# A change to a kernel

A Trainium2 kernel in raw Bass. Each change is traced through the code before it is run; then its result is given, and at the end why.

## The inputs

The reference program's inputs, by name, type and shape:

~~~text
L0_attn_x: float32 [1, 2048, 256]
L0_attn_W_qkv: float32 [2048, 256]
L0_attn_W_z: float32 [1024, 256]
L0_attn_W_b: float32 [16, 256]
L0_attn_W_a: float32 [16, 256]
L0_attn_W_out: float32 [256, 1024]
L0_attn_conv_w: float32 [2048, 1, 4]
L0_attn_dt_bias: float32 [16]
L0_attn_A_log: float32 [16]
L0_attn_norm_weight: float32 [64]
L0_ffn_norm_w: float32 [256]
L0_ffn_router_w: float32 [32, 256]
L0_ffn_w1: float32 [32, 256, 256]
L0_ffn_w2: float32 [32, 128, 256]
L0_ffn_sg: float32 [256, 256]
L0_ffn_su: float32 [256, 256]
L0_ffn_sd: float32 [256, 256]
~~~

## The kernel

This version passes the check below. Parts that the changes do not touch are left out, as marked.

~~~python
from contextlib import ExitStack
import concourse.bass as bass
from concourse import mybir
F32 = mybir.dt.float32
I32 = mybir.dt.int32
U32 = mybir.dt.uint32
ACT = mybir.ActivationFunctionType
ALU = mybir.AluOpType
X = mybir.AxisListType.X
P = 128
T, DIM = 2048, 256
KD = DIM // P
NB = T // P
NP = NB // 2
NK, NV, DH = 8, 16, 64
C = 64
KT = NK // 2
H = C // 2
TAPS = 4
QKV = 2 * NK * DH + NV * DH
ZD = NV * DH
UT = ZD // P
W2 = 2 * P
WX = W2 + TAPS - 1
RP = min(P, NB * NV)
RG = NB * NV // RP
E, I, TOPK = 32, 128, 4
EV = E + 2
UNIT = KD * 2 * I + DIM
STRIDE = T + P
WIDE = DIM + 2
TILES = TOPK * T // P + E - 1
SLOTS = 8
LN_EPS, EPS = 1e-5, 1e-6
MAGIC = 0x5F3759DF
POOL_STEPS = 22
EL = 5 + 2 * (H - 1)
ITEMS = [("shared", b) for b in range(NB)] + [("tile", j) for j in range(TILES)]
def weave(*threads):
    spots = [((k + 0.5) / len(t), n, k, item) for n, t in enumerate(threads) for k, item in enumerate(t)]
    return [s[3] for s in sorted(spots, key=lambda s: s[:3])]
def tiles_of(first, count):
    out = []
    for gg in range(first, first + count):
        out += [("proj", 2 * gg), ("mul", 2 * gg)]
        if gg > first:
            out += [("tap", gg - 1), ("silu", gg - 1)]
        out += [("proj", 2 * gg + 1), ("mul", 2 * gg + 1)]
    gg = first + count - 1
    return out + [("tap", gg), ("silu", gg)]
def chain_of(b):
    out = []
    for n in (2 * b, 2 * b + 1):
        out += [("ks", n), ("sd", n)]
        if n + 1 < 2 * NB:
            out += [("kqs", n + 1), ("ebload", n + 2)]
        out += [("r", n), ("u", n), ("ue", n), ("up", n), ("ku", n), ("su", n), ("au", n), ("oe", n)]
    return out
def tail_of(b):
    return [("osq", b), ("z", b, 0), ("nin", b), ("zs", b, 0), ("npow", b), ("z", b, 1), ("zs", b, 1), ("yn", b), ("yt", b, 0),
            ("yg", b, 0), ("yt", b, 1), ("yg", b, 1), ("op", b), ("x2", b), ("lnp", b), ("xin", b + 1), ("xn", b), ("rmp", b),
            ("hh", b), ("ht", b), ("rt", b), ("mx", b), ("ex", b), ("base", b), ("tk", b), ("rank", b), ("slot", b), ("send", b),
            ("blank", b + 2)]
def schedule():
    out = [("xload", 0), ("dload", 0), ("dload", 1), ("ebload", 0)]
    for p in range(NP + 2):
        q = p - 1
        built = 0 <= q < NP
        first = []
        if built:
            solve = [("nl", q)] + [("el", q, j) for j in range(H - 1)]
            first = weave(solve, tiles_of(8 * q + 4, 4) + [("vt", 2 * q), ("vx", 2 * q)])
            first += [("xt", q), ("pm", q), ("pe", q), ("tm", q), ("tc", q)]
            if q == 0:
                first += [("kqs", 0), ("ebload", 1)]
        chain, end = 2 * p - 3, 2 * p - 4
        out += weave(*(t for t in (first, chain_of(chain) if 0 <= chain < NB else [],
                                   tail_of(end) if 0 <= end < NB else []) if t))
        second = []
        if p < NP:
            second = [("xload", p + 1)] if p + 1 < NP else []
            second += tiles_of(8 * p, 4) + [("ss", p), ("kt", p, 0), ("ssq", p), ("rpow", p), ("kt", p, 1)]
            second += [("kn", p, 0), ("kn", p, 1), ("kb", p, 0), ("ke", p, 0), ("kb", p, 1), ("ke", p, 1)]
            for s in range(2):
                second += [("scan", 2 * p + s), ("kk", p, s), ("nt", p, s)]
            second += [("dload", 2 * p + 2), ("dload", 2 * p + 3), ("lx", p)]
        if built:
            second += [("vt", 2 * q + 1), ("vx", 2 * q + 1)]
        chain, end = 2 * p - 2, 2 * p - 3
        closing = tail_of(end) if 0 <= end < NB else []
        if p == NP + 1:
            closing = []
            step = 0
            for item in tail_of(end):
                closing.append(item)
                if item[0] in ("x2", "xn", "rt", "ex", "tk", "rank", "slot", "send") and step < NB - 3:
                    closing.append(("experts", step))
                    step += 1
            closing += [("lists", 0), ("experts", step), ("rows", 0), ("experts", step + 1), ("table", 0)]
            closing += [("experts", n) for n in range(step + 2, len(ITEMS) + 2)]
        out += weave(*(t for t in (second, chain_of(chain) if 0 <= chain < NB else [], closing) if t))
        if p == NP:
            out += [("early", 0)]
        if p == NP + 1:
            pass
    return out
SCHEDULE = schedule()
class Chain:
    def __init__(self, engine, sem):
        self.engine, self.sem, self.count = engine, sem, 0
    def done(self, instruction):
        self.count += 1
        instruction.then_inc(self.sem, 1)
        self.engine.wait_ge(self.sem, self.count)
def wait(engine, sem, value):
    if value > 0:
        engine.wait_ge(sem, value)
def gated_delta_moe(nc, x, w_qkv, w_z, w_ab, w_out, conv_w, dt_bias, a_log, head_w, ffn_w, w_router, w12, out):
    ctx = ExitStack()
    with ctx:
        def sem(name):
            return ctx.enter_context(nc.semaphore(name))
        def sb(name, *dims, dt=F32):
            t = ctx.enter_context(nc.sbuf_tensor(name, [P] + list(dims), dt))
            return t[(slice(None),) * (len(dims) + 1)]
        def region(name, size):
            whole, used = sb(name, size), [0]
            def carve(*dims):
                n = 1
                for d in dims:
                    n *= d
                a = whole[:, used[0]:used[0] + n]
                used[0] += n
                assert used[0] <= size, (name, used[0])
                names = "abcde"[:len(dims)]
                return a.rearrange(f"p ({' '.join(names)}) -> p {' '.join(names)}", **dict(zip(names, dims))) if len(dims) > 1 else a
            def rewind(at=0):
                used[0] = at
            def here():
                return used[0]
            return whole, carve, rewind, here
        base = nc.dram_tensor("base", (T, DIM), F32).ap()
        slotted = nc.dram_tensor("slotted", (E * STRIDE + P, WIDE), F32).ap()
        picked = nc.dram_tensor("picked", (TOPK * T, DIM), F32).ap()
        xtd = nc.dram_tensor("xtd", (KD, P, T + TAPS - 1), F32).ap()
        htd = nc.dram_tensor("htd", (KD, P, T), F32).ap()
        tab = nc.dram_tensor("tab", (4, NB * NV, P), F32).ap()
# ... lines 148 to 151 left out
        lx = carve(C, 2 * NV)
        nl = carve(H, H)
        tl = carve(H, H)
        tmp = carve(256)
# ... lines 156 to 161 left out
        at = carve(4, NV, C)
# ... lines 163 to 185 left out
        xt2 = hold(3, KD, WX)
# ... lines 187 to 213 left out
        before_me = sb("before_me", P)
        ones = sb("ones", P)
        parind = sb("parind", 2)
        kbm = sb("kbm", 2)
        notfirst = sb("notfirst", 1)
        zero3 = sb("zero3", TAPS - 1)
        mhalf = sb("mhalf", 16)
        beta, nbeta, dec = sb("beta", NB, NV), sb("nbeta", NB, NV), sb("dec", NB, NV)
        ec = sb("ec", NB, 2, KT, 2)
        bl = sb("bl", 2, NP, H)
        cw = sb("cw", QKV // P, TAPS)
        fw = sb("fw", DIM)
        wr = sb("wr", KD, E)
        hw = sb("hw", 1)
        rin = sb("rin", 32)
        rn = sb("rn", 4, 32)
        nrm = sb("nrm", 4, NV)
        small = sb("small", 24, 16)
        xin = sb("xin", DIM)
# ... lines 233 to 243 left out
        blank = sb("blank", WIDE)
# ... lines 245 to 248 left out
        ps = [ctx.enter_context(nc.psum_tensor(f"ps{n}", [P, 512], F32)) for n in range(8)]
        banks = [t[:, :] for t in ps]
        W = banks[0:3]
        W3, OA, OB, UA, UB = banks[3:8]
        O, U = (OA, OB), (UA, UB)
        s_in, s_w, s_pool, s_vch = (sem(n) for n in ("inputs_loaded", "weights_loaded", "pool_steps", "vector_steps"))
        s_xt = [sem(f"xt_loaded_{k}") for k in range(3)]
# ... lines 256 to 258 left out
        s_y = [sem(f"tile_rows_sent_{k}") for k in range(SLOTS)]
        s_f = [sem(f"picked_in_{k}") for k in range(4)]
        s_o = [sem(f"out_stored_{k}") for k in range(2)]
        s_acc = [sem(f"base_in_{k}") for k in range(2)]
        s_hts = [sem(f"hts_in_{k}") for k in range(2)]
        S = {n: sem(n) for n in (
            "consts", "xc_out", "xsq_out", "xn_out", "xt_t", "xt_out", "xt_stored", "ab_mm", "beta_tanh", "sp_in", "sp_exp", "sp_ln",
            "alog_exp", "gate_out", "sum_mm", "sum_exp", "tab_in", "tab_t", "tab_out", "tab_stored", "bl_in", "wo_out",
            "proj_mm", "mul_out", "tap", "silu_out", "sqr_out", "ss_mm", "ssq_out", "rn_out", "kt_mm", "kn_out", "kb_mm", "ke_out",
            "scan_out", "kk_mm", "at_out", "lx_out", "el", "xt_turned", "pm_mm", "pe_out", "tm_mm", "te_out", "vt_mm", "vx_out",
            "eb_in", "kqs_out", "ks_mm", "sd_out", "r_out", "u_mm", "ue_out", "up_out", "ku_mm", "s_out", "au_mm", "o_out",
            "osq_out", "nin_out", "npow_out", "yn_out", "z_mm", "zs_out", "yt_mm", "yg_out", "op_mm", "x_in", "x2_out", "ln_in",
            "ln_pow", "rms_in", "rms_pow", "h_out", "base_out", "base_stored", "h_t", "htb_in", "ht_stored", "rt_mm", "rt_in", "rt_exp",
            "hot_out", "rank_mm", "rank_in", "slot_out", "sent", "blank_sent", "rows_out", "rows_t", "table_out",
            "x_t", "ht_in", "up_mm", "silu_done", "act_out", "act_t", "act_in", "down_mm", "y_done", "fin_out")}
        def half(e):
            return slice(C * e, C * e + C)
        def bank_of(g):
            return W[(g % 8 + (0 if g % 16 >= 8 else 2)) % 3]
        def heads(ap, hp):
            return ap.rearrange("p (kt hp r) d -> p kt hp r d", kt=KT, hp=2)[:, :, hp, :, :]
        block = ctx.enter_context(nc.Block())
        @block.sync
        def _(sp):
# ... lines 283 to 288 left out
            by_rank = slotted[0:E * STRIDE, :].rearrange("(e r) w -> r e w", e=E)
            def blank_ranks(t):
                sp.wait_ge(S["blank_sent"], 16 * (t + 1))
                sp.dma_start(by_rank[t * P:(t + 1) * P, :, :],
                             blank.unsqueeze(1).broadcast_to([P, E, WIDE])).then_inc(S["blank_sent"], 16)
            sp.wait_ge(S["consts"], 2)
            sp.dma_start(slotted[E * STRIDE:E * STRIDE + P, :], blank).then_inc(S["blank_sent"], 16)
            sp.wait_ge(S["xt_out"], NB // 2)
            for k in range(KD):
                sp.dma_start(xtd[k, :, 0:TAPS - 1], zero3).then_inc(S["xt_stored"], 16)
                sp.dma_start(xtd[k, :, TAPS - 1:T + TAPS - 1], xts[:, k, :]).then_inc(S["xt_stored"], 16)
            sp.wait_ge(S["tab_out"], 4)
            sp.dma_start(tab.rearrange("q (g p) t -> p q g t", p=RP), rows8[0:RP, :, :, :]).then_inc(S["tab_stored"], 16)
            sp.wait_ge(S["tab_stored"], 16)
            for e in range(2):
                for kb in range(2):
                    at_ = C * e + H * kb
                    sp.dma_start(bl[at_:at_ + H, kb, :, :],
                                 tab[3, :, at_:at_ + H].rearrange("(p m) t -> m p t", p=NP)).then_inc(S["bl_in"], 16)
            sp.wait_ge(S["xt_stored"], 16 * 2 * KD)
            def stage(name, *ix):
                if name == "xload":
                    p, = ix
                    wait(sp, S["z_mm"], 4 * (p - 3) + 4)
                    wait(sp, S["proj_mm"], 16 * (p - 3) + 16)
                    sp.dma_start(xt2[:, p % 3, :, :], xtd[:, :, W2 * p:W2 * p + WX].rearrange("k p t -> p k t")).then_inc(s_xt[p % 3], 16)
                if name == "dload" and ix[0] < NB:
                    b, = ix
                    wait(sp, S["at_out"], 2 * (b - 2) + 2)
                    for e in range(2):
                        src = tab[0, b * NV:(b + 1) * NV, half(e)].unsqueeze(0).broadcast_to([C, NV, C])
                        sp.dma_start(decay[half(e), b % 2, :, :], src).then_inc(s_d[b % 2], 16)
                if name == "ebload" and ix[0] < 2 * NB:
                    n, = ix
                    b, e = n // 2, n % 2
                    wait(sp, S["kqs_out"], 2 * n)
                    for kind in range(2):
                        rows = tab[1 + kind, b * NV:(b + 1) * NV, half(e)].rearrange("(kt hp r) t -> hp kt r t", kt=KT, hp=2)
                        for hp in range(2):
                            for r in range(2):
                                sp.dma_start(eb[half(hp), kind, :, r, :],
                                             rows[hp, :, r, :].unsqueeze(0).broadcast_to([C, KT, C])).then_inc(S["eb_in"], 16)
                if name == "xin" and ix[0] < NB:
                    b, = ix
                    sp.wait_ge(S["x2_out"], b)
                    sp.dma_start(xin, x[b * P:(b + 1) * P, :]).then_inc(S["x_in"], 16)
                if name == "base":
                    b, = ix
                    sp.wait_ge(S["base_out"], b + 1)
                    sp.dma_start(base[b * P:(b + 1) * P, :], row[:, 2, :]).then_inc(S["base_stored"], 16)
                    sp.wait_ge(S["htb_in"], b + 1)
                    sp.dma_start(htd[:, :, b * P:(b + 1) * P].rearrange("k p t -> p k t"), htb).then_inc(S["ht_stored"], 16)
                    if b == NB - 1:
                        load_results(1, b, b + 1)
                if name == "blank" and ix[0] <= NB:
                    blank_ranks(ix[0])
                if name == "early":
                    sp.wait_ge(S["te_out"], 2 * NP)
                    sp.wait_ge(S["vt_mm"], 2 * NB)
                    sp.wait_ge(S["at_out"], 2 * NB)
                    load_experts(0)
                if name == "oe" and ix[0] == 2 * NB - 1:
                    sp.wait_ge(S["au_mm"], 2 * NB)
                    sp.wait_ge(S["s_out"], 2 * NB)
                    load_experts(1)
                    load_results(0, 0, NB - 1)
            def load_experts(k):
                lo, hi = parts[k][0] * UNIT, parts[k][1] * UNIT
                sp.dma_start(arena[:, lo:hi], w12[:, lo:hi]).then_inc(s_ew[k], 16)
            def load_results(k, lo, hi):
                sp.wait_ge(S["base_stored"], 16 * hi)
                sp.wait_ge(S["ht_stored"], 16 * hi)
                sp.dma_start(hts[:, :, lo * P:hi * P], htd[:, :, lo * P:hi * P].rearrange("k p t -> p k t")).then_inc(s_hts[k], 16)
                sp.dma_start(acc[:, lo:hi, :], base[lo * P:hi * P, :].rearrange("(b p) d -> p b d", p=P)).then_inc(s_acc[k], 16)
            blank_ranks(0)
            blank_ranks(1)
            for item in SCHEDULE:
                stage(*item)
            sp.wait_ge(S["table_out"], 1)
            sp.wait_ge(S["sent"], 16 * TOPK * NB)
            sp.wait_ge(S["blank_sent"], 16 * (NB + 2))
            for j in range(TILES):
                at_ = sp.value_load(table[0:1, 0, j:j + 1], min_val=0, max_val=E * STRIDE)
                wait(sp, s_y[j % SLOTS], 16 * (j // SLOTS))
                sp.dma_start(xrow[:, j % SLOTS, :], slotted[bass.ds(at_, P), :]).then_inc(s_x[j % SLOTS], 16)
            sp.wait_ge(S["down_mm"], len(ITEMS))
            for k in range(SLOTS):
                sp.wait_ge(s_y[k], 16 * ((TILES - 1 - k) // SLOTS + 1))
            rows = picked.rearrange("(b p k) d -> b p k d", k=TOPK, b=NB)
            for b in range(NB):
                wait(sp, S["fin_out"], b - 3)
                sp.dma_start(fin4[:, b % 4, :, :], rows[b]).then_inc(s_f[b % 4], 16)
            for k in range(2):
                sp.wait_ge(s_o[k], 16 * (NB // 2))
        def eliminate(engine, e, p, j):
            rows, cols = H - 1 - j, j + 1
            step = EL * p + 5 + 2 * j
            t = tmp[:, 0:rows * cols].rearrange("p (i k) -> p i k", i=rows)
            engine.wait_ge(S["el"], step)
            e.tensor_tensor(t, nl[:, j + 1:H, j:j + 1].broadcast_to([P, rows, cols]),
                            tl[:, j:j + 1, 0:cols].broadcast_to([P, rows, cols]), ALU.mult).then_inc(S["el"], 1)
            engine.wait_ge(S["el"], step + 1)
            e.tensor_tensor(tl[:, j + 1:H, 0:cols], tl[:, j + 1:H, 0:cols], t, ALU.add).then_inc(S["el"], 1)
        @block.gpsimd
        def _(pool):
            g = nc.gpsimd
            steps = [0]
            def build(ins):
                steps[0] += 1
                ins.then_inc(s_pool, 1)
                pool.wait_ge(s_pool, steps[0])
            def keep(ap, pattern, base_, mult, op=ALU.is_ge, fill=0.0):
                build(g.affine_select(out=ap, in_=ap, pattern=pattern, compare_op=op, fill=fill, base=base_, channel_multiplier=mult))
# ... lines 402 to 416 left out
            build(g.memset(parind, 1.0))
            keep(parind, [[-DH, 2]], 0, 1)
            keep(parind, [[DH, 2]], DH - 1, -1)
            build(g.memset(kbm, 0.0))
            for q in range(4):
                build(g.memset(kbm[H * q:H * q + H, q % 2:q % 2 + 1], 1.0))
            build(g.memset(delta, 0.0))
            for e in range(2):
                keep(delta.rearrange("p (h i) -> p h i", h=NV), [[0, NV], [-1, C]], -C * e, 1, ALU.not_equal, 1.0)
            build(g.memset(bl, 0.0))
            build(g.memset(mhalf, -0.5))
            build(g.memset(state, 0.0))
            build(g.iota(iota, pattern=[[1, E]], base=0, channel_multiplier=0, allow_small_or_imprecise_dtypes=True))
            build(g.memset(ones, 1.0))
            build(g.memset(before_me, 1.0))
            keep(before_me, [[1, P]], -1, -1)
            build(g.iota(expert_at, pattern=[[STRIDE, E]], base=0, channel_multiplier=0, allow_small_or_imprecise_dtypes=True))
            build(g.iota(lane[:, 0:1], pattern=[[1, 1]], base=0, channel_multiplier=1, allow_small_or_imprecise_dtypes=True))
            build(g.iota(dest, pattern=[[1, TOPK]], base=-P * TOPK, channel_multiplier=TOPK, allow_small_or_imprecise_dtypes=True))
            build(g.memset(cnt[:, 0, :], 0.0))
            build(g.memset(blank, 0.0))
            g.memset(blank[:, DIM + 1:DIM + 2], 1.0).then_inc(S["consts"], 1)
            def power(out_, in_, name):
                g.tensor_tensor(out_, in_, mhalf[:, 0:in_.shape[1]], ALU.pow).then_inc(S[name], 1)
            def stage(name, *ix):
                if name == "rpow":
                    p, = ix
                    pool.wait_ge(S["ssq_out"], p + 1)
                    wait(pool, S["yn_out"], 2 * (p - 3))
                    for k in range(2):
                        power(rn[:, p % 4, 16 * k:16 * k + 16], rin[:, 16 * k:16 * k + 16], "rn_out")
                if name == "nl":
                    p, = ix
                    pool.wait_ge(S["bl_in"], 64)
                    pool.wait_ge(S["lx_out"], p + 1)
                    wait(pool, S["tm_mm"], p)
                    wait(pool, S["xt_turned"], 2 * p)
                    at_ = EL * p
                    def scaled(k):
                        return bl[:, k, p, :].unsqueeze(2).broadcast_to([P, H, H])
                    g.tensor_tensor(nl, lx[:, 0:H, :], scaled(0), ALU.mult).then_inc(S["el"], 1)
                    g.tensor_tensor(tl, lx[:, H:C, :], scaled(1), ALU.mult).then_inc(S["el"], 1)
                    pool.wait_ge(S["el"], at_ + 2)
                    g.tensor_tensor(nl, nl, tl, ALU.add).then_inc(S["el"], 1)
                    pool.wait_ge(S["el"], at_ + 3)
                    flat = tl.rearrange("p a b -> p (a b)")
                    g.memset(flat, 0.0).then_inc(S["el"], 1)
                    pool.wait_ge(S["el"], at_ + 4)
                    g.memset(flat[:, 0:H * H:H + 1], 1.0).then_inc(S["el"], 1)
                if name == "el" and ix[1] < POOL_STEPS:
                    eliminate(pool, g, *ix)
                if name == "kqs":
                    n, = ix
                    b, e, p = n // 2, n % 2, n // 4
                    lo = C * (n % 4)
                    pool.wait_ge(S["eb_in"], 128 * (n + 1))
                    pool.wait_ge(S["ke_out"], b + 1)
                    wait(pool, S["ks_mm"], n - 1)
                    for kind in range(2):
                        to = C * (kind if e == 0 else 1 - kind)
# ... lines 477 to 479 left out
                if name == "sd":
                    n, = ix
                    pool.wait_ge(S["ks_mm"], n + 1)
                    wait(pool, S["s_out"], n)
                    pool.wait_ge(S["sum_exp"], 7)
                    g.tensor_tensor(state, state, ec[:, n // 2, n % 2, :, :].unsqueeze(3).broadcast_to([P, KT, 2, DH]),
                                    ALU.mult).then_inc(S["sd_out"], 1)
                if name == "npow":
                    b, = ix
                    pool.wait_ge(S["nin_out"], b + 1)
                    power(nrm[:, 1, :], nrm[:, 0, :], "npow_out")
                if name == "lnp":
                    b, = ix
                    pool.wait_ge(S["ln_in"], b + 1)
                    power(small[:, 18, 0:1], small[:, 19, 0:1], "ln_pow")
                if name == "rmp":
                    b, = ix
                    pool.wait_ge(S["rms_in"], b + 1)
                    power(small[:, 20, 0:1], small[:, 21, 0:1], "rms_pow")
                if name == "send":
                    b, = ix
                    pool.wait_ge(S["slot_out"], b + 1)
                    pool.wait_ge(S["blank_sent"], 16 * (b + 2))
                    for k in range(TOPK):
                        g.indirect_dma_start(out=slotted, out_offset=bass.IndirectOffsetOnAxis(ap=slots[:, k:k + 1], axis=0),
# ... lines 505 to 507 left out
            def experts(n):
                if n < 2 or ITEMS[n - 2][0] != "tile":
                    return
                j = ITEMS[n - 2][1]
                pool.wait_ge(S["y_done"], n - 1)
                to = xrow[:, j % SLOTS, DIM + 1:DIM + 2].bitcast(U32)
                g.indirect_dma_start(out=picked, out_offset=bass.IndirectOffsetOnAxis(ap=to, axis=0), in_=yrow[:, j % SLOTS, :],
                                     in_offset=None, bounds_check=TOPK * T - 1, oob_is_err=False).then_inc(s_y[j % SLOTS], 16)
# ... lines 516 to 518 left out
        def _(act):
# ... lines 520 to 548 left out
            def stage(name, *ix):
# ... lines 550 to 555 left out
                if name == "silu":
# ... lines 557 to 559 left out
                    if jj < 4:
                        wait(act, S["kqs_out"], 8 * (p - 1))
                        wait(act, S["kk_mm"], 2 * (p - 1))
                        dst = kqn[:, p % 2, 1 - jj // 2, 2 * (jj % 2):2 * (jj % 2) + 2, :]
                    else:
                        wait(act, S["vt_mm"], 4 * p)
                        dst = vraw[:, 2 * (jj - 4):2 * (jj - 3), :]
                    a.activation(dst, ca[:, gg % 2, :, :], ACT.Silu).then_inc(S["silu_out"], 1)
                    if jj < 4:
                        act.wait_ge(S["silu_out"], gg + 1)
                        wait(act, S["pm_mm"], p)
                        wait(act, S["lx_out"], p)
                        a.activation(sq[:, 2 * jj:2 * jj + 2, :], dst, ACT.Square).then_inc(S["sqr_out"], 1)
                if name == "ke":
# ... lines 574 to 577 left out
                if name == "tc":
                    p, = ix
                    turned = xt_.rearrange("p i m -> p m i")
                    act.wait_ge(S["xt_turned"], 2 * p + 2)
                    wait(act, S["u_mm"], 4 * p)
                    a.activation(tt[:, :, 0:H], turned, ACT.Copy, scale=kbm[:, 0:1])
                    for e in range(2):
                        own = slice(C * e + H, C * e + C)
                        a.activation(tt[own, :, H:C], turned[own], ACT.Copy)
                    act.wait_ge(S["tm_mm"], p + 1)
                    for k in range(2):
                        for e in range(2):
                            over = slice(C * e, C * e + H)
                            ins = a.activation(tt[over, NV * k:NV * k + NV, H:C], W[k][over, :].rearrange("p (m i) -> p m i", m=NV),
                                               ACT.Copy)
                        ins.then_inc(S["te_out"], 1)
                if name == "ue":
                    n, = ix
# ... lines 596 to 661 left out
        def _(dve):
            v = nc.vector
            done = Chain(dve, s_vch).done
            def rsqrt(y, value, tmp_, half_):
                done(v.tensor_scalar(tmp_.bitcast(I32), value.bitcast(I32), 1, None, ALU.logical_shift_right))
                done(v.tensor_scalar(y.bitcast(I32), tmp_.bitcast(I32), -1.0, float(MAGIC), ALU.mult, ALU.add))
                done(v.tensor_scalar(half_, value, -0.5, None, ALU.mult))
                for _ in range(3):
                    done(v.tensor_tensor(tmp_, y, y, ALU.mult))
                    done(v.tensor_tensor(tmp_, tmp_, half_, ALU.mult))
                    done(v.scalar_tensor_tensor(out=y, in0=tmp_, scalar=1.5, in1=y, op0=ALU.add, op1=ALU.mult))
# ... lines 673 to 675 left out
            done(v.tensor_scalar(mean, mean, 1.0 / DIM, None, ALU.mult))
            v.tensor_tensor(xc, xall, mean.unsqueeze(2).broadcast_to([P, NB, DIM]), ALU.subtract).then_inc(S["xc_out"], 1)
            dve.wait_ge(S["xsq_out"], 1)
            done(v.tensor_reduce(var, xsq.rearrange("p (b d) -> p b d", b=NB), X, ALU.add))
            done(v.tensor_scalar(var, var, 1.0 / DIM, LN_EPS, ALU.mult, ALU.add))
            rsqrt(rstd, var, t0, t1)
            v.tensor_tensor(xc, xc, rstd.unsqueeze(2).broadcast_to([P, NB, DIM]), ALU.mult).then_inc(S["xn_out"], 1)
            dve.wait_ge(S["ab_mm"], 1)
            dve.wait_ge(S["beta_tanh"], 1)
# ... lines 685 to 687 left out
            done(v.tensor_scalar(zn, za, -1.0, None, ALU.mult))
            v.tensor_tensor(zn, zn, za, ALU.min).then_inc(S["sp_in"], 1)
            done(v.tensor_scalar(beta, gb[:, 1, :, :], 0.5, 0.5, ALU.mult, ALU.add))
            v.tensor_scalar(nbeta, beta, -1.0, None, ALU.mult)
# ... lines 692 to 694 left out
            done(v.tensor_scalar(alg, alg, -1.0, None, ALU.mult))
            v.tensor_tensor(gb[:, 0, :, :], za, alg.unsqueeze(1).broadcast_to([P, NB, NV]), ALU.mult).then_inc(S["gate_out"], 1)
            dve.wait_ge(S["consts"], 1)
            dve.wait_ge(S["sum_exp"], 2)
# ... lines 699 to 712 left out
            def stage(name, *ix):
# ... lines 714 to 729 left out
                if name == "kn":
# ... lines 731 to 735 left out
                    v.tensor_tensor(ktok[:, b % 4, :, :], W[2 - 2 * s].rearrange("p (h d) -> p h d", h=NK),
                                    rn[:, p % 4, 8 * s:8 * s + 8].unsqueeze(2).broadcast_to([P, NK, DH]), ALU.mult).then_inc(S["kn_out"], 1)
                if name == "scan":
                    b, = ix
                    dve.wait_ge(s_d[b % 2], 32 * (b // 2 + 1))
                    d = decay[:, b % 2, :, :].rearrange("p h i -> p (h i)")
                    v.tensor_tensor_scan(d, d, delta, 0.0, ALU.mult, ALU.add).then_inc(S["scan_out"], 1)
                if name == "nt":
                    p, s = ix
                    b = 2 * p + s
                    dve.wait_ge(S["kk_mm"], b + 1)
                    dve.wait_ge(S["scan_out"], b + 1)
                    wait(dve, S["pm_mm"], p)
                    wait(dve, S["au_mm"], 2 * (b - 3))
                    for hp in range(2):
# ... lines 751 to 753 left out
                        v.tensor_tensor(to[:, s, :, hp, :, :], kq[:, :, 0, :].unsqueeze(2).broadcast_to([P, KT, 2, C]), d, ALU.mult)
                        v.tensor_tensor(heads(at[:, b % 4, :, :], hp), kq[:, :, 1, :].unsqueeze(2).broadcast_to([P, KT, 2, C]), d,
                                        ALU.mult).then_inc(S["at_out"], 1)
                if name == "lx":
                    p, = ix
                    dve.wait_ge(S["at_out"], 4 * p + 4)
                    wait(dve, S["tm_mm"], p)
                    wait(dve, S["te_out"], 2 * p)
                    v.transpose(lx, ntx).then_inc(S["lx_out"], 1)
                if name == "el" and ix[1] >= POOL_STEPS:
                    eliminate(dve, v, *ix)
                if name == "xt":
                    p, = ix
                    dve.wait_ge(S["el"], EL * (p + 1))
                    v.transpose(xt_, tl).then_inc(S["xt_turned"], 1)
                    v.transpose(xr, tl.rearrange("p i j -> p j i")).then_inc(S["xt_turned"], 1)
                if name == "pe":
                    p, = ix
                    dve.wait_ge(S["pm_mm"], p + 1)
                    for k in range(2):
                        v.tensor_tensor(pq[:, NV * k:NV * k + NV, :], W[1 + k].rearrange("p (m i) -> p m i", m=NV),
                                        nbeta[:, 2 * p + k, :].unsqueeze(2).broadcast_to([P, NV, H]), ALU.mult).then_inc(S["pe_out"], 1)
                if name == "vx":
                    b, = ix
                    dve.wait_ge(S["vt_mm"], 2 * b + 2)
                    for k in range(2):
                        src = W[(2, 0)[k] if b % 2 == 0 else 1 + k].rearrange("p (h d) -> p h d", h=NV // 2)
                        v.tensor_tensor(vx[:, b % 2, 8 * k:8 * k + 8, :], src,
                                        beta[:, b, 8 * k:8 * k + 8].unsqueeze(2).broadcast_to([P, NV // 2, DH]),
                                        ALU.mult).then_inc(S["vx_out"], 1)
                if name == "r":
                    n, = ix
                    b, e = n // 2, n % 2
                    dve.wait_ge(S["ks_mm"], n + 1)
                    dve.wait_ge(S["vx_out"], 2 * b + 2)
                    wait(dve, S["ku_mm"], n - 1)
                    for hp in range(2):
# ... lines 791 to 793 left out
                if name == "up":
# ... lines 795 to 797 left out
                    for hp in (1, 0):
# ... lines 799 to 801 left out
                        v.tensor_tensor(heads(rr[half(e)], hp), U[hp][half(e), :].rearrange("p (kt r d) -> p kt r d", kt=KT, r=2),
                                        scale.unsqueeze(3).broadcast_to([C, KT, 2, DH]), ALU.mult).then_inc(S["up_out"], 1)
                if name == "su":
                    n, = ix
# ... lines 806 to 818 left out
                if name == "yn":
# ... lines 820 to 825 left out
                    o = otok[:, b % 2, :, :]
                    v.tensor_tensor(o, o, nrm[:, 3, :].unsqueeze(2).broadcast_to([P, NV, DH]), ALU.mult).then_inc(S["yn_out"], 1)
                if name == "yg":
                    b, k = ix
# ... lines 830 to 898 left out
            def spread_tiles():
# ... lines 900 to 913 left out
                v.tensor_scalar(w_at, w_at, float((EV - E) * UNIT), None, ALU.add)
                v.tensor_scalar(row_at, row_at, float(E * STRIDE), None, ALU.min).then_inc(S["rows_out"], 1)
            def experts(n):
                if n < len(ITEMS):
# ... lines 918 to 922 left out
                if n >= 2:
# ... lines 924 to 926 left out
                    if kind == "shared":
                        dve.wait_ge(s_acc[max(0, j - NB + 2)], 16)
                        v.tensor_tensor(acc[:, j, :], y, acc[:, j, :], ALU.add).then_inc(S["y_done"], 1)
                    else:
# ... lines 931 to 944 left out
        def _(pe):
# ... lines 946 to 976 left out
            def stage(name, *ix):
                if name == "proj":
                    g, = ix
                    p, t, values = g // 16, g % 8, g % 16 >= 8
                    pe.wait_ge(s_xt[p % 3], 16 * (p // 3 + 1))
                    if t >= 3:
                        pe.wait_ge(S["tap"], 6 * ((g - 3) // 2) + 5 + (g - 3) % 2)
                    elif values:
                        if t == 0:
                            pe.wait_ge(S["at_out"], 4 * p + 4)
                        elif p > 0:
                            pe.wait_ge(S["vx_out"], 2 * (2 * p - 1) + t)
                        else:
                            pe.wait_ge(S["at_out"], 4 * p + 1 + t)
                    elif p > 0:
                        if t == 0:
                            pe.wait_ge(S["pe_out"], 2 * p)
                        else:
                            pe.wait_ge(S["te_out"], 2 * (p - 1) + t)
                    for k in range(KD):
                        m = (g % 16) * P
# ... lines 998 to 1032 left out
                if name == "kk":
# ... lines 1034 to 1036 left out
                    if s == 1:
                        pe.wait_ge(S["at_out"], 4 * p + 1)
                    for e in range(2):
                        lo = P * s + C * e
                        for kt in range(KT):
                            for hp in range(2):
                                to = W[(0, 1, 2, 0)[2 * s + hp]][half(e), P * kt:P * kt + P].rearrange("p (k i) -> p k i", k=2)
                                ins = mm(to, kqn[half(hp), p % 2, 0, kt, lo:lo + C], kqn[half(hp), p % 2, :, kt, lo:lo + C],
                                         start=True, stop=True)
                    ins.then_inc(S["kk_mm"], 1)
                if name == "pm":
                    p, = ix
                    pe.wait_ge(S["xt_turned"], 2 * p + 2)
                    pe.wait_ge(S["tap"], 6 * (8 * p + 7) + 6)
                    pe.wait_ge(S["vx_out"], 2 * (2 * p) + 1)
                    for m in range(2 * NV):
                        for e in range(2):
                            k = (m + NV * e) % (2 * NV)
                            ins = mm(W[1 + k // NV][C * e + H:C * e + C, H * (k % NV):H * (k % NV) + H],
                                     ntx[C * e:C * e + H, H:C, k], xr[C * e:C * e + H, :, k], start=True, stop=True)
                    ins.then_inc(S["pm_mm"], 1)
                if name == "tm":
                    p, = ix
                    pe.wait_ge(S["pe_out"], 2 * p + 2)
                    pe.wait_ge(S["vx_out"], 2 * (2 * p) + 2)
                    for m in range(2 * NV):
                        for e in range(2):
                            k = (m + NV * e) % (2 * NV)
                            ins = mm(W[k // NV][C * e:C * e + H, H * (k % NV):H * (k % NV) + H],
                                     pq[C * e + H:C * e + C, k, :], xt_[C * e + H:C * e + C, :, k], start=True, stop=True)
                    ins.then_inc(S["tm_mm"], 1)
                if name == "vt":
                    b, = ix
                    q, s = b // 2, b % 2
                    pe.wait_ge(S["silu_out"], 8 * q + 8)
                    for k in range(2):
                        if s == 0:
                            pe.wait_ge(S["tap"], 6 * (8 * q + 6 + k) + 6 - k)
                        elif q < NP - 1:
                            pe.wait_ge(S["at_out"], 4 * (q + 1) + 2 + k)
                        else:
                            pe.wait_ge(S["te_out"], 2 * q + 2)
                        for j in range(4):
                            ins = tr(W[(2, 0)[k] if s == 0 else 1 + k][:, P * j:P * j + P], vraw[:, 4 * k + j, P * s:P * s + P], ident)
                        ins.then_inc(S["vt_mm"], 1)
                if name == "ks":
                    n, = ix
# ... lines 1084 to 1100 left out
                if name == "u":
                    n, = ix
                    b, e = n // 2, n % 2
                    pe.wait_ge(S["r_out"], 2 * n + 2)
                    pe.wait_ge(S["te_out"], 2 * (n // 4) + 2)
                    for kt in range(KT):
                        for r in range(2):
# ... lines 1108 to 1123 left out
                if name == "au":
                    n, = ix
                    b, e = n // 2, n % 2
                    pe.wait_ge(S["at_out"], 2 * b + 2)
                    for kt in range(KT):
                        for r in range(2):
# ... lines 1130 to 1193 left out
            def experts(n):
# ... lines 1195 to 1204 left out
                if n < len(ITEMS):
# ... lines 1206 to 1208 left out
                    if kind == "shared":
                        pe.wait_ge(s_hts[max(0, j - NB + 2)], 16)
                        if n == 0:
                            pe.wait_ge(s_ew[0], 16)
# ... lines 1213 to 1249 left out
def kernel(L0_attn_x, L0_attn_W_qkv, L0_attn_W_z, L0_attn_W_b, L0_attn_W_a, L0_attn_W_out, L0_attn_conv_w, L0_attn_dt_bias,
# ... lines 1251 to 1254 left out
    def ktiles(w):
        w = np.asarray(w)
        return np.ascontiguousarray(w.reshape(w.shape[0] // P, P, w.shape[1]).transpose(1, 0, 2))
    def rows(w):
        w = np.asarray(w).reshape(-1)
        return np.ascontiguousarray(np.broadcast_to(w, (P, w.shape[0])))
# ... lines 1261 to 1264 left out
    arrays = {
# ... lines 1266 to 1273 left out
        "head_w": np.ascontiguousarray(np.tile(np.asarray(L0_attn_norm_weight), 2).reshape(P, 1)),
# ... lines 1275 to 1281 left out
    aps = [nc.dram_tensor(f"in_{n}", a.shape, F32, kind="ExternalInput").ap() for n, a in arrays.items()]
    out = nc.dram_tensor("out", (T, DIM), F32, kind="ExternalOutput").ap()
# ... lines 1284 to 1287 left out
~~~

## The check

Each version is built for the chip and then run in the instruction-level simulator with its race detector on. The run must end, and the outputs must be finite and agree with the reference within bounds. A version can fail by a data race, a semaphore race, a deadlock, NaN or inf, wrong values, a read of memory that it has not written, or a refusal by the build. The simulator fills memory that was never written with NaN and refuses most reads of bytes that still belong to an earlier tile.

## Change 1, to the kernel above

~~~diff
--- before.py
+++ after.py
@@ -33,8 +33,9 @@
 SLOTS = 8
 LN_EPS, EPS = 1e-5, 1e-6
 MAGIC = 0x5F3759DF
-POOL_STEPS = 22
-EL = 5 + 2 * (H - 1)
+SPLIT = 6
+EL = 2 * (H - 1)
+ER = 2 * (H - 1 - SPLIT)
 ITEMS = [("shared", b) for b in range(NB)] + [("tile", j) for j in range(TILES)]
 def weave(*threads):
     spots = [((k + 0.5) / len(t), n, k, item) for n, t in enumerate(threads) for k, item in enumerate(t)]
@@ -62,7 +63,7 @@
             ("hh", b), ("ht", b), ("rt", b), ("mx", b), ("ex", b), ("base", b), ("tk", b), ("rank", b), ("slot", b), ("send", b),
             ("blank", b + 2)]
 def schedule():
-    out = [("xload", 0), ("dload", 0), ("dload", 1), ("ebload", 0)]
+    out = [("dload", 0), ("dload", 1), ("ebload", 0)]
     for p in range(NP + 2):
         q = p - 1
         built = 0 <= q < NP
@@ -70,7 +71,7 @@
         if built:
             solve = [("nl", q)] + [("el", q, j) for j in range(H - 1)]
             first = weave(solve, tiles_of(8 * q + 4, 4) + [("vt", 2 * q), ("vx", 2 * q)])
-            first += [("xt", q), ("pm", q), ("pe", q), ("tm", q), ("tc", q)]
+            first += [("xt", q), ("tl", q + 1), ("pm", q), ("pe", q), ("tm", q), ("tc", q)]
             if q == 0:
                 first += [("kqs", 0), ("ebload", 1)]
         chain, end = 2 * p - 3, 2 * p - 4
@@ -84,6 +85,10 @@
             for s in range(2):
                 second += [("scan", 2 * p + s), ("kk", p, s), ("nt", p, s)]
             second += [("dload", 2 * p + 2), ("dload", 2 * p + 3), ("lx", p)]
+            if p < 2:
+                second += [("blank", p)]
+            if p == 0:
+                second += [("tl", 0)]
         if built:
             second += [("vt", 2 * q + 1), ("vx", 2 * q + 1)]
         chain, end = 2 * p - 2, 2 * p - 3
@@ -220,7 +225,7 @@
         mhalf = sb("mhalf", 16)
         beta, nbeta, dec = sb("beta", NB, NV), sb("nbeta", NB, NV), sb("dec", NB, NV)
         ec = sb("ec", NB, 2, KT, 2)
-        bl = sb("bl", 2, NP, H)
+        bl = sb("bl", NP, H)
         cw = sb("cw", QKV // P, TAPS)
         fw = sb("fw", DIM)
         wr = sb("wr", KD, E)
@@ -265,7 +270,7 @@
             "consts", "xc_out", "xsq_out", "xn_out", "xt_t", "xt_out", "xt_stored", "ab_mm", "beta_tanh", "sp_in", "sp_exp", "sp_ln",
             "alog_exp", "gate_out", "sum_mm", "sum_exp", "tab_in", "tab_t", "tab_out", "tab_stored", "bl_in", "wo_out",
             "proj_mm", "mul_out", "tap", "silu_out", "sqr_out", "ss_mm", "ssq_out", "rn_out", "kt_mm", "kn_out", "kb_mm", "ke_out",
-            "scan_out", "kk_mm", "at_out", "lx_out", "el", "xt_turned", "pm_mm", "pe_out", "tm_mm", "te_out", "vt_mm", "vx_out",
+            "scan_out", "kk_mm", "at_out", "lx_out", "nl_pool", "nl_dve", "tl_out", "el_pool", "el_dve", "xt_turned", "pm_mm", "pe_out", "tm_mm", "te_out", "vt_mm", "vx_out",
             "eb_in", "kqs_out", "ks_mm", "sd_out", "r_out", "u_mm", "ue_out", "up_out", "ku_mm", "s_out", "au_mm", "o_out",
             "osq_out", "nin_out", "npow_out", "yn_out", "z_mm", "zs_out", "yt_mm", "yg_out", "op_mm", "x_in", "x2_out", "ln_in",
             "ln_pow", "rms_in", "rms_pow", "h_out", "base_out", "base_stored", "h_t", "htb_in", "ht_stored", "rt_mm", "rt_in", "rt_exp",
@@ -297,15 +302,16 @@
             for k in range(KD):
                 sp.dma_start(xtd[k, :, 0:TAPS - 1], zero3).then_inc(S["xt_stored"], 16)
                 sp.dma_start(xtd[k, :, TAPS - 1:T + TAPS - 1], xts[:, k, :]).then_inc(S["xt_stored"], 16)
+            sp.wait_ge(S["xt_stored"], 16 * 2 * KD)
+            sp.dma_start(xt2[:, 0, :, :], xtd[:, :, 0:WX].rearrange("k p t -> p k t")).then_inc(s_xt[0], 16)
             sp.wait_ge(S["tab_out"], 4)
             sp.dma_start(tab.rearrange("q (g p) t -> p q g t", p=RP), rows8[0:RP, :, :, :]).then_inc(S["tab_stored"], 16)
             sp.wait_ge(S["tab_stored"], 16)
             for e in range(2):
                 for kb in range(2):
                     at_ = C * e + H * kb
-                    sp.dma_start(bl[at_:at_ + H, kb, :, :],
+                    sp.dma_start(bl[at_:at_ + H, :, :],
                                  tab[3, :, at_:at_ + H].rearrange("(p m) t -> m p t", p=NP)).then_inc(S["bl_in"], 16)
-            sp.wait_ge(S["xt_stored"], 16 * 2 * KD)
             def stage(name, *ix):
                 if name == "xload":
                     p, = ix
@@ -360,8 +366,6 @@
                 sp.wait_ge(S["ht_stored"], 16 * hi)
                 sp.dma_start(hts[:, :, lo * P:hi * P], htd[:, :, lo * P:hi * P].rearrange("k p t -> p k t")).then_inc(s_hts[k], 16)
                 sp.dma_start(acc[:, lo:hi, :], base[lo * P:hi * P, :].rearrange("(b p) d -> p b d", p=P)).then_inc(s_acc[k], 16)
-            blank_ranks(0)
-            blank_ranks(1)
             for item in SCHEDULE:
                 stage(*item)
             sp.wait_ge(S["table_out"], 1)
@@ -380,15 +384,19 @@
                 sp.dma_start(fin4[:, b % 4, :, :], rows[b]).then_inc(s_f[b % 4], 16)
             for k in range(2):
                 sp.wait_ge(s_o[k], 16 * (NB // 2))
-        def eliminate(engine, e, p, j):
-            rows, cols = H - 1 - j, j + 1
-            step = EL * p + 5 + 2 * j
-            t = tmp[:, 0:rows * cols].rearrange("p (i k) -> p i k", i=rows)
-            engine.wait_ge(S["el"], step)
+        def scale_rows(e, p, q):
+            at_ = slice(H * q, H * q + H)
+            return e.tensor_tensor(nl[at_], lx[at_, H * (q % 2):H * (q % 2) + H, :],
+                                   bl[at_, p, :].unsqueeze(2).broadcast_to([H, H, H]), ALU.mult)
+        def eliminate(engine, e, p, j, lo, hi, scratch, name, step):
+            rows, cols = H - 1 - j, hi - lo
+            t = scratch[:, 0:rows * cols].rearrange("p (i k) -> p i k", i=rows)
+            if step % (2 * (H - 1 - lo)):
+                engine.wait_ge(S[name], step)
             e.tensor_tensor(t, nl[:, j + 1:H, j:j + 1].broadcast_to([P, rows, cols]),
-                            tl[:, j:j + 1, 0:cols].broadcast_to([P, rows, cols]), ALU.mult).then_inc(S["el"], 1)
-            engine.wait_ge(S["el"], step + 1)
-            e.tensor_tensor(tl[:, j + 1:H, 0:cols], tl[:, j + 1:H, 0:cols], t, ALU.add).then_inc(S["el"], 1)
+                            tl[:, j:j + 1, lo:hi].broadcast_to([P, rows, cols]), ALU.mult).then_inc(S[name], 1)
+            engine.wait_ge(S[name], step + 1)
+            e.tensor_tensor(tl[:, j + 1:H, lo:hi], tl[:, j + 1:H, lo:hi], t, ALU.add).then_inc(S[name], 1)
         @block.gpsimd
         def _(pool):
             g = nc.gpsimd
@@ -423,7 +431,6 @@
             build(g.memset(delta, 0.0))
             for e in range(2):
                 keep(delta.rearrange("p (h i) -> p h i", h=NV), [[0, NV], [-1, C]], -C * e, 1, ALU.not_equal, 1.0)
-            build(g.memset(bl, 0.0))
             build(g.memset(mhalf, -0.5))
             build(g.memset(state, 0.0))
             build(g.iota(iota, pattern=[[1, E]], base=0, channel_multiplier=0, allow_small_or_imprecise_dtypes=True))
@@ -438,6 +445,13 @@
             g.memset(blank[:, DIM + 1:DIM + 2], 1.0).then_inc(S["consts"], 1)
             def power(out_, in_, name):
                 g.tensor_tensor(out_, in_, mhalf[:, 0:in_.shape[1]], ALU.pow).then_inc(S[name], 1)
+            def reset(p):
+                wait(pool, S["xt_turned"], 2 * p)
+                pool.wait_ge(S["lx_out"], max(p, 1))
+                flat = tl.rearrange("p a b -> p (a b)")
+                g.memset(flat, 0.0).then_inc(S["tl_out"], 1)
+                pool.wait_ge(S["tl_out"], 2 * p + 1)
+                g.memset(flat[:, 0:H * H:H + 1], 1.0).then_inc(S["tl_out"], 1)
             def stage(name, *ix):
                 if name == "rpow":
                     p, = ix
@@ -450,21 +464,17 @@
                     pool.wait_ge(S["bl_in"], 64)
                     pool.wait_ge(S["lx_out"], p + 1)
                     wait(pool, S["tm_mm"], p)
-                    wait(pool, S["xt_turned"], 2 * p)
-                    at_ = EL * p
-                    def scaled(k):
-                        return bl[:, k, p, :].unsqueeze(2).broadcast_to([P, H, H])
-                    g.tensor_tensor(nl, lx[:, 0:H, :], scaled(0), ALU.mult).then_inc(S["el"], 1)
-                    g.tensor_tensor(tl, lx[:, H:C, :], scaled(1), ALU.mult).then_inc(S["el"], 1)
-                    pool.wait_ge(S["el"], at_ + 2)
-                    g.tensor_tensor(nl, nl, tl, ALU.add).then_inc(S["el"], 1)
-                    pool.wait_ge(S["el"], at_ + 3)
-                    flat = tl.rearrange("p a b -> p (a b)")
-                    g.memset(flat, 0.0).then_inc(S["el"], 1)
-                    pool.wait_ge(S["el"], at_ + 4)
-                    g.memset(flat[:, 0:H * H:H + 1], 1.0).then_inc(S["el"], 1)
-                if name == "el" and ix[1] < POOL_STEPS:
-                    eliminate(pool, g, *ix)
+                    scale_rows(g, p, 0).then_inc(S["nl_pool"], 1)
+                if name == "el":
+                    p, j = ix
+                    if j == 0:
+                        pool.wait_ge(S["nl_pool"], p + 1)
+                        pool.wait_ge(S["nl_dve"], 3 * p + 3)
+                        pool.wait_ge(S["tl_out"], 2 * p + 2)
+                    eliminate(pool, g, p, j, 0, min(SPLIT, j + 1), tmp, "el_pool", EL * p + 2 * j)
+                if name == "tl":
+                    p, = ix
+                    reset(p)
                 if name == "kqs":
                     n, = ix
                     b, e, p = n // 2, n % 2, n // 4
@@ -760,11 +770,24 @@
                     wait(dve, S["tm_mm"], p)
                     wait(dve, S["te_out"], 2 * p)
                     v.transpose(lx, ntx).then_inc(S["lx_out"], 1)
-                if name == "el" and ix[1] >= POOL_STEPS:
-                    eliminate(dve, v, *ix)
+                if name == "nl":
+                    p, = ix
+                    dve.wait_ge(S["bl_in"], 64)
+                    dve.wait_ge(S["lx_out"], p + 1)
+                    wait(dve, S["tm_mm"], p)
+                    for q in range(1, 4):
+                        scale_rows(v, p, q).then_inc(S["nl_dve"], 1)
+                if name == "el" and ix[1] >= SPLIT:
+                    p, j = ix
+                    if j == SPLIT:
+                        dve.wait_ge(S["nl_pool"], p + 1)
+                        dve.wait_ge(S["nl_dve"], 3 * p + 3)
+                        dve.wait_ge(S["tl_out"], 2 * p + 2)
+                    eliminate(dve, v, p, j, SPLIT, j + 1, lx.rearrange("p a b -> p (a b)"), "el_dve", ER * p + 2 * (j - SPLIT))
                 if name == "xt":
                     p, = ix
-                    dve.wait_ge(S["el"], EL * (p + 1))
+                    dve.wait_ge(S["el_pool"], EL * (p + 1))
+                    dve.wait_ge(S["el_dve"], ER * (p + 1))
                     v.transpose(xt_, tl).then_inc(S["xt_turned"], 1)
                     v.transpose(xr, tl.rearrange("p i j -> p j i")).then_inc(S["xt_turned"], 1)
                 if name == "pe":
~~~

### Trace

1. Hunks in order.
- Constants: `POOL_STEPS` goes; `SPLIT = 6`, `EL = 62`, `ER = 50` (H = 32).
- Schedule: `("xload", 0)` removed; `("tl", q + 1)` after `xt`; `("blank", p)` for p < 2 and `("tl", 0)` after `("lx", 0)`.
- `bl` shrinks to [P, NP, H].
- Semaphore `el` becomes `nl_pool`, `nl_dve`, `tl_out`, `el_pool`, `el_dve`.
- SP: the first `xt2` load moves ahead of the `tab` store; the `bl` destination loses `kb`; `blank_ranks(0)`, `(1)` leave the prologue.
- `scale_rows` is new; `eliminate` takes columns `lo:hi`, a scratch and a conditional wait.
- Pool: `memset(bl)` removed; `reset` new; `nl` covers partitions 0:32; `el` runs columns 0:6.
- DVE: `nl` covers partitions 32:128; `el` runs columns 6:j+1 with `lx` as scratch; `xt` waits on both counters.

2. First `xt2` load. It waits `xt_stored` 16·2·2 = 64, all four stores, and adds 16 to `s_xt[0]`, which `proj` needs at p = 0. The old `xload` 0 waits were negative and skipped. It now precedes `tab_out >= 4`. The carve of `xt2` (`hold`) and the prologue users are partly left out, so aliasing with prologue buffers is not judged.

3. Blanking. SP order: prologue DMA (16), blank 0 waits 16 (32), blank 1 waits 32 (48) in trip p = 1, tail 0's blank 2 waits 48 in trip p = 2. `send` b = 0 waits 32, b = 1 waits 48. Each DMA waits for the previous one, so every count is unambiguous, and the final 16·18 = 288 equals 1 + 17 DMAs.

4. `bl`. Four DMAs cover partitions 0:32, 32:64, 64:96, 96:128, each [32, 8, 32]: all bytes are written, so the memset is not needed. Both readers wait `bl_in >= 64`. Does `build` count change anything? It counts itself through `steps`; waits on `s_pool` in left-out lines cannot be seen. Partition q uses rows H·(q%2), which matches the old `kb` for `at_ = C*e + H*kb`.

5. Legality of `scale_rows`. Output and both inputs start at partition 32q with 32 partitions, the same quadrant, as the Trainium skill, "VectorE: DVE Perf Modes", requires of two SBUF inputs. Shapes: `lx[at_, 32 rows, :]` is [32, 32, 32], equal to the broadcast. All are SBUF, legal for Pool.

6. Scratch sizes. Pool: j = 0 is 31·1, j = 5 is 26·6 = 156, the maximum, within 256. DVE: (31−j)(j−5) peaks at j = 18 with 13·13 = 169, within the 2048 of `lx`.

7. Counters. Pool runs 31 steps, 62 increments per p; DVE runs j = 6..30, 25 steps, 50 increments. The skip `step % (2*(H-1-lo))` is `% 62` for Pool and `% 50` for DVE, zero only at the first step of each p. `xt` p = 0 waits 62 and 50; p = 7 waits 496 and 400. The counts agree.

8. Column split. Pool reads and writes `tl[..., 0:min(6, j+1)]`, DVE `tl[..., 6:j+1]`; the elements are disjoint. Columns of the inverse are independent given `nl`, and column c ≥ 6 is first touched at j = c, when row c holds the 1.0 of `flat[:, 0:H*H:H+1]`. The arithmetic equals the old.

9. Skipped wait, Pool. At `el` (p, 0) `tmp` was last read by the final add of p−1. Chain: that add raises `el_pool` to 62p, DVE `xt` p−1 waits for it and raises `xt_turned` to 2p, and `reset(p)` on Pool waits `xt_turned >= 2p`. Closed by that line. For DVE, `xt` p−1 itself waits `el_dve >= 50p` before anything later.

10. `lx` as scratch: does the DVE multiply at j = 6 overwrite `lx` while `scale_rows` reads it? It waits `nl_pool >= p+1` and `nl_dve >= 3p+3`, covering all four readers. The next `v.transpose(lx, ntx)` for p+1 lies in the second half of the trip, after `xt` p with its `el_dve` wait. Ordered both ways.

11. `nl` rewrite for trip p+1 against the reads of trip p. Pool's own reads finished through its `el_pool` waits. DVE's reads: Pool `nl` waits `lx_out >= p+2`, and that transpose was issued after DVE's `el_dve` wait in `xt`. DVE `nl` against Pool's reads: `xt` waited `el_pool`. Both also keep `tm_mm >= p+1`.

12. `reset(0)`. It waits `lx_out >= 1`, met by `("lx", 0)` just before it. The old first write of `tl` also waited `bl_in >= 64` and came after `memset(bl)`; `lx` 0 follows `dload`, issued after `tab_stored`, so the prologue's table store is done. `tl_out` goes 1, 2; the wait 2p+1 separates the two memsets.

13. `reset(q+1)` timing. It now runs right after `xt` q, waiting only `xt_turned >= 2q+2` and `lx_out >= q+1` (already met). The old writes to `tl` for q+1 waited `lx_out >= q+2` and `tm_mm >= q+1`; those waits leave the `tl` writes. Do `pm`, `pe`, `tm`, `tc` touch `tl`? By name they read `ntx`, `xr`, `pq`, `xt_` and write W and `pq`, `tt`. The last printed readers of `tl` in a trip are the two transposes, covered by `xt_turned`. The carve lines for `xt_`, `xr`, `pq` are left out. `nl` writers keep `tm_mm`, and `lx` waits `tm_mm` and `te_out`, which hints that `pq` or `xt_` share those two carves; nothing printed places them on `tl`, and the transposes read `tl` while writing `xt_` and `xr`.

14. Last trip: q = 7 emits `("tl", 8)`. It waits `xt_turned >= 16` and `lx_out >= 8`, both reached, so no hang. This is an extra write to `tl` after the last `xt`. Does the `early` expert load into `arena` overlap it? `early` waits `te_out >= 16`, `vt_mm >= 32`, `at_out >= 32`. `te_out` 16 derives from `xt_turned` 16, `u_mm` 28, `tm_mm` 8, `pe_out`, `pm_mm`, `vx_out`, `tap`: none passes through Pool after `reset(8)`. `vt_mm` 32 waits `te_out`, `silu_out`; `at_out` predates. No line waits `tl_out >= 18`. PE's earlier instructions woven before `pm` 7 depend on Pool stages scheduled before `xt` 7. Between `tm` 7 and `vt` 15 PE runs chain 14 items woven in: in trip p = 8, `second` is [`vt` 15, `vx` 15] at positions 0.25 and 0.75, chain 14 has `ks`, `u` at about 0.27, so `vt` 15 precedes `u` 28, and `ks` 28 waits on `kqs` 28, placed early in chain 13's second half. In the first weave, chain and tail items after `("tl", 8)` include `su`/`send`; tail items such as `rt`, `rank` do not need later Pool work unless `rmp` falls after it, which sits earlier (0.6 against about 0.92).

15. That leaves the memsets of `reset(8)` without a printed order before `load_experts(0)`. The waits of `early` name exactly the last uses of `xt_`, `vraw` and `decay`, which suggests the arena reuses that region, where `tl` is carved; the arena and `parts` lines are left out, so the overlap itself is not shown. If it overlaps, the DMA and the memset are unordered writes.

16. Weighing. Counts, shapes, values and deadlock checks close. The one open access is `reset(8)`: a write no later wait covers, against a DMA that reloads reused memory behind waits that skip Pool. In the old code every `tl` access was covered via `xt_turned` and `te_out`. The forecast is a data race there, resting on a likely but unprinted overlap; otherwise the version passes.

Verdict before the run: it fails with a data race (chance of passing: 42 in 100).

### Result

The version passed the check. It also gave the right result on a Trainium2 chip.

## Why change 1 passed

A near version failed with a data race:

~~~text
RaceCondition: Serialization hazard (Pool instruction with Q7 core 4 reading SBUF partitions 64-79 then Pool instruction with Q7 core 0 reading SBUF partitions 64-79): the earlier instruction completes at semaphore $227 >= 128 and engine Pool has only waited for $227 >= 64 when the current instruction issues; two Q7 cores both reading, or both writing, the same 16 SBUF partitions at the same time can corrupt data and hang the Pool engine (seen on trn2 hardware). Make the Pool engine wait for the earlier instruction's completion before it issues the current one.
Earlier instruction:
[cut]
~~~

From that version to this one:

~~~diff
--- before.py
+++ after.py
@@ -466,11 +466,9 @@
                     wait(pool, S["tm_mm"], p)
                     scale_rows(g, p, 0).then_inc(S["nl_pool"], 1)
-                    pool.wait_ge(S["nl_pool"], 2 * p + 1)
-                    scale_rows(g, p, 2).then_inc(S["nl_pool"], 1)
                 if name == "el":
                     p, j = ix
                     if j == 0:
-                        pool.wait_ge(S["nl_pool"], 2 * p + 2)
-                        pool.wait_ge(S["nl_dve"], 2 * p + 2)
+                        pool.wait_ge(S["nl_pool"], p + 1)
+                        pool.wait_ge(S["nl_dve"], 3 * p + 3)
                         pool.wait_ge(S["tl_out"], 2 * p + 2)
                     eliminate(pool, g, p, j, 0, min(SPLIT, j + 1), tmp, "el_pool", EL * p + 2 * j)
@@ -778,11 +776,11 @@
                     dve.wait_ge(S["lx_out"], p + 1)
                     wait(dve, S["tm_mm"], p)
-                    for q in range(1, 4, 2):
+                    for q in range(1, 4):
                         scale_rows(v, p, q).then_inc(S["nl_dve"], 1)
                 if name == "el" and ix[1] >= SPLIT:
                     p, j = ix
                     if j == SPLIT:
-                        dve.wait_ge(S["nl_pool"], 2 * p + 2)
-                        dve.wait_ge(S["nl_dve"], 2 * p + 2)
+                        dve.wait_ge(S["nl_pool"], p + 1)
+                        dve.wait_ge(S["nl_dve"], 3 * p + 3)
                         dve.wait_ge(S["tl_out"], 2 * p + 2)
                     eliminate(dve, v, p, j, SPLIT, j + 1, lx.rearrange("p a b -> p (a b)"), "el_dve", ER * p + 2 * (j - SPLIT))
~~~

The weak spot is `scale_rows` on Pool, because it works on a partition slice. The rule comes from the message and its core counting: Q7 cores are counted from the operand's start partition, and two cores must not read the same 16 partitions at once.

The near version ran `scale_rows(g, p, 2)`. There `at_` is 64:96, so core 0 reads partitions 64-79, which is the later instruction of the message. An earlier Pool instruction starting at partition 0 reads those partitions with core 4. The wait `nl_pool >= 2 * p + 1` covered the q = 0 call, but not the earlier instruction of the message.

The earlier instruction is cut from the message. It is likely the last indirect DMA of `("send", 1)`: the wait `16 * TOPK * NB` implies 64 per block, so 128 after block 1, and `("nl", 2)` is the first `nl` after any `send`.

This version keeps only `scale_rows(g, p, 0)` on Pool. Start 0 puts cores 0 and 1 on partitions 0-31, the same map as full-width instructions, so no second core meets them. Quadrants 1 to 3 go to `for q in range(1, 4)` on DVE, counted by `3 * p + 3`. The prologue's offset `kbm` memsets are each serialized by `build`.

The trace in hindsight. Step 15 says the `reset(8)` memsets are "without a printed order before `load_experts(0)`". Step 14 examined only the three waits inside `early` and assumed SP had no others. SP runs `SCHEDULE` in order. Before `early`, chain 14 gives `("kqs", 29), ("ebload", 30)`, where SP executes `wait(sp, S["kqs_out"], 2 * n)` = 60. That count likely needs Pool's `kqs` 29, which is issued after `("tl", 8)`. The Trainium skill, "TensorE: Matmul & The Clock Gate", calls GPSIMD per-Q7 strict FIFO, so the memsets have likely finished by then. The run shows no such race.

Step 14 also misplaces `u` 28: 5.5/24 = 0.23, before `vt` 15 at 0.25. It misplaces `su` too: `su` 27 sits at 21.5/24 = 0.90, before `("tl", 8)` at 59.5/64 = 0.93. The forecast of step 16 rested on step 15 and on an overlap of `tl` and `arena` that is not printed, and it was wrong.

Step 5 closed with "All are SBUF, legal for Pool" and never checked the core map of the slice, which is where the near version failed.

To carry over. When a change gives Pool an instruction on a partition slice, count its Q7 cores from the slice's start partition; if its start or an earlier Pool instruction's is not 0, check that it waits for earlier Pool instructions in which another core reads the partitions it reads, or writes those it writes. Before calling a write unordered against a DMA, list every wait the issuing engine has already passed, not only those beside the DMA.
